# A change to a kernel

A Trainium2 kernel in raw Bass. Each change is traced through the code before it is run; then its result is given, and at the end why.

## The inputs

From the reference program:

~~~python
kernel_name = 'mk_lm_tower_d1_tok_ids512_r4_6e5a39'
~~~

The reference program's inputs, by name, type and shape:

~~~text
x: int32 [2, 1024]
mask_BS_i1_0: int32 [2, 1024]
itok_BS_0_999: int32 [2, 1024]
itok_BS_0_63: int32 [2, 1024]
mask_BS_i0_1: int32 [2, 1024]
mask_BS_b0_1: bool [2, 1024]
L0_tok_emb: float32 [128, 192]
L0_tok_Wq: float32 [2, 192, 192]
L0_tok_bq: float32 [2, 192]
L0_tok_Wk: float32 [2, 192, 192]
L0_tok_bk: float32 [2, 192]
L0_tok_Wv: float32 [2, 192, 192]
L0_tok_bv: float32 [2, 192]
L0_tok_Wo: float32 [2, 192, 192]
L0_tok_bo: float32 [2, 192]
L0_tok_W1: float32 [2, 768, 192]
L0_tok_b1: float32 [2, 768]
L0_tok_W2: float32 [2, 192, 768]
L0_tok_b2: float32 [2, 192]
L0_tok_g1: float32 [2, 192]
L0_tok_beta1: float32 [2, 192]
L0_tok_g2: float32 [2, 192]
L0_tok_beta2: float32 [2, 192]
L0_tok_gf: float32 [192]
L0_tok_betaf: float32 [192]
L0_tok_Wc: float32 [128, 192]
L0_tok_bc: float32 [128]
L0_attn_decay_logit: float32 [128]
L0_attn_W_out: float32 [128, 128]
L0_attn_b_out: float32 [128]
L0_attn_conv_w: float32 [128, 1, 5]
L0_attn_conv_b: float32 [128]
L0_attn_ln1_g: float32 [128]
L0_attn_ln1_b: float32 [128]
L0_attn_ln2_g: float32 [128]
L0_attn_ln2_b: float32 [128]
L0_attn_W1: float32 [256, 128]
L0_attn_b1: float32 [256]
L0_attn_W2: float32 [128, 256]
L0_attn_b2: float32 [128]
L0_ffn_Wg: float32 [128, 8]
L0_ffn_bg: float32 [8]
L0_ffn_W1: float32 [8, 128, 512]
L0_ffn_b1: float32 [8, 512]
L0_ffn_W2: float32 [8, 512, 128]
L0_ffn_b2: float32 [8, 128]
~~~

## The kernel

This version passes the check below. Parts that the changes do not touch are left out, as marked.

~~~python
from contextlib import ExitStack
import numpy as np
import concourse.bass as bass
from concourse import mybir
ALU = mybir.AluOpType
ACT = mybir.ActivationFunctionType
AX = mybir.AxisListType
F32 = mybir.dt.float32
BF16 = mybir.dt.bfloat16
F16 = mybir.dt.float16
I32 = mybir.dt.int32
U8 = mybir.dt.uint8
P = 128
B, T = 2, 1024
NB = T // P
CH = 512
NC = T // CH
BPC = CH // P
L, D, H, FF = 2, 192, 12, 768
DH = D // H
DLO, DHI = P, D - P
DM = 128
HID = 256
KC = 5
E, EH = 8, 512
EPS = 1e-5
BAND_OUT = -1e9
KB_HI, KB_LO = -9984.0, -16.0
Q_ROWS = ((0, 16, 32), (48, 64), (80,))
K_ROWS = ((0, 48, 80), (16, 64), (32,))
NPIECE = 96
R_BIAS = 96
R_FULL = 98
R_MAX = 100
K_NAT = 100
K_ALL = 103
VW = 3 * DH + 1
HH = H // 2
LEAD = 24
PV_LAG = 4
NT = (B * T + E * (P - 1)) // P
REGION = B * T + P
ROWS = E * REGION
RW = 2 * DM + 2
NO_TOKEN = float(1 << 30)
XBUF, WBUF, OBUF = 4, 3, 4
WB = EH + EH // P + DM
RT_BASE = 0
RT_STARTS = RT_BASE + E
RT_TILE = RT_STARTS + B * NB
RT_E = RT_TILE + NT
RT_TOKEN = RT_E + E
RT_PREFER = RT_TOKEN + NB
RT_WIDTH = RT_PREFER + E
SHARE = 6
RING = 6
U = NB * H
ROW = U - LEAD
def window(n):
    return [m for m in (n - 1, n, n + 1) if 0 <= m < NB]
def program(nc, x, pad, emb, wqkv, wo, w1, w2, rw, lnl, lnf, wc, ident, band, cols, decay, convw, wout, bo2,
            ln12, aw1, ab1, aw2, ab2, wg, bg, mwb, mw2, mb2, route, earlier, qrows, krows, out):
    with ExitStack() as ctx:
        def sb(name, shape, dt):
            return ctx.enter_context(nc.sbuf_tensor(name, shape, dt))
        work_sems = []
        def sem(name, work=True):
            s = ctx.enter_context(nc.semaphore(name))
            if work:
                work_sems.append(s)
            return s
        ps = [ctx.enter_context(nc.psum_tensor(f"bank{i}", [P, CH], F32)) for i in range(8)]
        psb = [p[:, :].bitcast(BF16) for p in ps]
        vst = sb("vst", [P, NB, H, VW], BF16)
        xa = sb("xa", [P, T], F32)
        xb = sb("xb", [P, T], F32)
        ata = sb("ata", [P, T], F32)
        atb = sb("atb", [P, T], F32)
        wqa = sb("wqa", [P, 3 * D], F32)
        wqb = sb("wqb", [P, 3 * D], F32)
        woa = sb("woa", [P, D], F32)
        wob = sb("wob", [P, D], F32)
        w1a = sb("w1a", [P, FF], F32)
        w1b = sb("w1b", [P, FF], F32)
        w2s = sb("w2s", [P, FF // P, D], F32)
        rwb = sb("rwb", [P, D], F32)
        lna = sb("lna", [P, 4], F32)
        lnb = sb("lnb", [P, 4], F32)
        lfa = sb("lfa", [P, 2], F32)
        lfb = sb("lfb", [P, 2], F32)
        wca = sb("wca", [P, DM], F32)
        wcb = sb("wcb", [P, DM], F32)
        embs = sb("embs", [P, D], F32)
        idf = sb("idf", [P, P], F32)
# ... lines 95 to 101 left out
        epst = sb("epst", [P, 1], F32)
# ... lines 103 to 124 left out
        stt_ = sb("bnst", [P, 4, 6], F32)
        mv = sb("mv", [P, 4, 2], F32)
        ve = sb("ve", [P, 4], F32)
        rstd = sb("rstd", [P, 4], F32)
        cst = sb("cst", [P, NB, 6], F32)
        cmv = sb("cmv", [P, 2, NB, 2], F32)
        cve = sb("cve", [P, 2, NB], F32)
        crs = sb("crs", [P, 2, NB], F32)
        zt = sb("zt", [P, 2, D], F32)
        dcol = sb("dcol", [P, 4], F32)
        cw = sb("cw", [P, KC], F32)
        diag = sb("diag", [P, KC, DM], F32)
        wos = sb("wos", [P, DM], F32)
        bo2s = sb("bo2s", [2, DM], F32)
        l12 = sb("l12", [P, 4], F32)
# ... lines 140 to 152 left out
        before = sb("before", [P, P], BF16)
# ... lines 154 to 160 left out
        zrow = sb("zrow", [P, RW], F32)
        xn = sb("xn", [P, T + KC - 1], F32)
        with ExitStack() as layers:
            def lsb(name, shape, dt):
                return layers.enter_context(nc.sbuf_tensor(name, shape, dt))
            stack = lsb("stack", [P, 2 * H, T], BF16)
            nat = lsb("nat", [P, NB, 2 * H, NPIECE], BF16)
            p32 = lsb("p32", [P, RING, 3 * P], F32)
            p1 = lsb("p1", [P, RING, 3 * P], F16)
            p2 = lsb("p2", [P, RING, 3 * P], F16)
            hid = lsb("hid", [P, FF // P, CH], F32)
        h0 = sb("h0", [P, T], F32)
        xm = sb("xm", [P, T], F32)
# ... lines 174 to 181 left out
        with ExitStack() as retention:
            def rsb(name, width):
                return retention.enter_context(nc.sbuf_tensor(name, [P, width], F32))[:, :]
            x1 = rsb("x1", T)
# ... lines 186 to 196 left out
        xs = nc.dram_tensor("xs", [ROWS, RW], F32, kind="Internal").ap()
        idsi = hid[:, 0:2, :].rearrange("p a b -> p (a b)").bitcast(I32)
        oneh = hid[:, 2:4, :].rearrange("p a b -> p (a b)")
        pfull = hid[0:H, 0:4, :].rearrange("p (i a) b -> p i (a b)", i=2)
        padw = (ata[0:1, :], atb[0:1, :])
        arrive = sem("arrive", False)
        go = sem("go", False)
        spare = sem("spare", False)
        const_in = sem("const_in", False)
        setup = sem("setup", False)
        scattered = sem("scattered", False)
        moe_own = sem("moe_own", False)
        xt_in = [sem(f"xt_in{i}", False) for i in range(XBUF)]
        w_copied = sem("w_copied", False)
        xt_mm = sem("xt_mm", False)
        xt_copied = sem("xt_copied", False)
        e_mm = sem("e_mm", False)
        e_relu = sem("e_relu", False)
        ey_mm = sem("ey_mm", False)
        o_ready = sem("o_ready", False)
        dest_ready = sem("dest_ready", False)
        o_out = [sem(f"o_out{i}", False) for i in range(OBUF)]
        stage = sem("stage")
        ids_in = sem("ids_in")
        pad_in = sem("pad_in")
        kb_out = sem("kb_out")
        rows_in = sem("rows_in")
        onehot_ready = sem("onehot_ready")
        emb_mm = sem("emb_mm")
        emb_cp = sem("emb_cp")
        dve_own = sem("dve_own")
# ... lines 228 to 230 left out
        wrest_in = sem("wrest_in")
# ... lines 232 to 273 left out
        og_ready = sem("og_ready")
        oc_mm = sem("oc_mm")
        oc_copied = sem("oc_copied")
        y_mm = sem("y_mm")
        y_stats = sem("y_stats")
        y_rstd = sem("y_rstd")
        z_ready = sem("z_ready")
        z_mm = sem("z_mm")
        ln_out = sem("ln_out")
        h_mm = sem("h_mm")
        h_relu = sem("h_relu")
        h0_kept = sem("h0_kept")
        h_sums = sem("h_sums")
# ... lines 287 to 303 left out
        ROUNDS = 1 + L + 1
        class Link:
            def __init__(self, eng, own):
                self.eng, self.own, self.count = eng, own, 0
            def link(self, ins):
                self.count += 1
                ins.then_inc(self.own, 1)
                self.eng.wait_ge(self.own, self.count)
            def mark(self, ins):
                self.count += 1
                ins.then_inc(self.own, 1)
                return self.count
            def restart(self):
                self.count = 0
        class Stages:
            def __init__(self, eng):
                self.eng, self.count = eng, 0
            def meet(self):
                self.arrive()
                self.pass_()
            def arrive(self):
                self.count += 1
                self.eng.drain().then_inc(stage, 1)
            def pass_(self):
                self.eng.wait_ge(stage, 4 * self.count)
            def restart(self):
                self.count = 0
        def end_round(eng, r, clears=False):
            eng.drain().then_inc(arrive, 1)
            eng.wait_ge(arrive, 5 * r + 5)
            eng.sem_inc(spare, 1)
            if clears:
                eng.sem_clear(range(first, last + 1))
            eng.drain().then_inc(go, 1)
            eng.wait_ge(go, 5 * r + 5)
            eng.sem_inc(spare, 1)
        def blk(n, k=1):
            return slice(n * P, (n + k) * P)
        def nat_bank(v):
            return ps[v % 4] if v < LEAD else ps[v % 2]
        def half(b):
            return slice(b * HH, (b + 1) * HH)
# ... lines 346 to 356 left out
        def _(sp):
            def load_qkv(l):
                w = wqkv[bass.ds(l, 1), :, :].rearrange("o k n -> (o k) n")
                sp.dma_start(wqa[:, :], w[0:DLO, :]).then_inc(wqkv_in, 16)
                sp.dma_start(wqb[0:DHI + 1, :], w[DLO:D + 1, :]).then_inc(wqkv_in, 16)
            def load_rest(l):
                o = wo[bass.ds(l, 1), :, :].rearrange("o k n -> (o k) n")
                a = w1[bass.ds(l, 1), :, :].rearrange("o k n -> (o k) n")
                b = w2[bass.ds(l, 1), :, :].rearrange("o k n -> (o k) n")
                r = rw[bass.ds(l, 1), :, :].rearrange("o k n -> (o k) n")
                g = lnl[bass.ds(l, 1), :, :].rearrange("o k n -> (o k) n")
                for dst, src in ((woa[:, :], o[0:DLO, :]), (wob[0:DHI + 1, :], o[DLO:D + 1, :]),
                                 (w1a[:, :], a[0:DLO, :]), (w1b[0:DHI + 1, :], a[DLO:D + 1, :]),
                                 (w2s[:, :, :], b.rearrange("(j p) n -> p j n", p=P)),
                                 (rwb[0:DHI + 1, :], r[DLO:D + 1, :]),
                                 (lna[:, :], g[0:DLO, :]), (lnb[0:DHI, :], g[DLO:D, :])):
                    sp.dma_start(dst, src).then_inc(wrest_in, 16)
            for dst, src in consts[:early]:
                sp.dma_start(dst, src).then_inc(const_in, 16)
            sp.wait_ge(const_in, 16 * len(consts))
            sp.sem_inc(setup, 1)
            sp.wait_ge(setup, 5)
            with sp.Fori(0, B) as b:
                sp.dma_start(idsi, x[bass.ds(b, 1), :].to_broadcast([P, T])).then_inc(ids_in, 16)
                sp.dma_start(padu[:, :], pad[bass.ds(b, 1), :]).then_inc(pad_in, 16)
                load_qkv(0)
                sp.wait_ge(ids_in, 16)
                sp.wait_ge(wqkv_in, 32)
                end_round(sp, b * ROUNDS)
                with sp.Fori(0, L) as l:
                    sp.dma_start(stack[R_BIAS:R_MAX, 0:H, :].rearrange("p h t -> p (h t)"), qrows).then_inc(rows_in, 16)
                    sp.dma_start(stack[R_MAX:K_ALL, H:2 * H, :].rearrange("p h t -> p (h t)"), krows).then_inc(rows_in, 16)
                    for h in range(H):
                        sp.dma_start(stack[R_BIAS:R_MAX, H + h, :], kbrow[0:1, :, :]).then_inc(kb_out, 16)
                    load_rest(l)
                    for n in range(NB):
# ... lines 393 to 399 left out
                    sp.wait_ge(wqkv_in, 32)
                    sp.wait_ge(wrest_in, 128)
                    end_round(sp, b * ROUNDS + 1 + l)
                sp.dma_start(mwbs[:, :, 0:EH + EH // P], mwb).then_inc(mw_in, 16)
                sp.dma_start(mw2s[:, :, :, :], mw2).then_inc(mw_in, 16)
                sp.dma_start(mwbs[:, :, EH + EH // P:WB], mb2.unsqueeze(0).to_broadcast([P, E, DM])).then_inc(mw_in, 16)
                sp.wait_ge(mw_in, 48)
                sp.wait_ge(tail_ready, 1)
                for e in range(E):
                    row = sp.value_load(tail[0:1, e:e + 1], min_val=0, max_val=ROWS - P)
                    sp.dma_start(xs[bass.ds(row, P), :], zrow[:, :]).then_inc(tail_out, 16)
                sp.wait_ge(tail_out, 16 * E)
                end_round(sp, b * ROUNDS + 1 + L)
            sp.wait_ge(scattered, 16 * B * NB)
            for i in range(NT):
                row = sp.value_load(toi[0:1, 1, i:i + 1], min_val=0, max_val=ROWS - P)
                if i >= XBUF:
                    sp.wait_ge(xt_mm, i - XBUF + 1)
                    sp.wait_ge(o_ready, i - XBUF + 1)
                    sp.wait_ge(dest_ready, i - XBUF + 1)
                sp.dma_start(xt[:, i % XBUF, :], xs[bass.ds(row, P), :]).then_inc(xt_in[i % XBUF], 16)
        @block.gpsimd
        def _(pool):
# ... lines 423 to 433 left out
            pool.sem_clear(pool_own)
            pool.wait_ge(const_in, 16 * len(consts))
            pool.drain().then_inc(setup, 1)
            pool.wait_ge(setup, 5)
            def rstd_of(j):
                pool.wait_ge(y_stats, j + 1)
                ch.link(nc.gpsimd.tensor_tensor(ve[:, j % 4:j % 4 + 1], mv[:, j % 4, 1:2], epst[:, :], ALU.add))
                nc.gpsimd.tensor_tensor(rstd[:, j % 4:j % 4 + 1], ve[:, j % 4:j % 4 + 1], colc[:, 3:4],
                                        ALU.pow).then_inc(y_rstd, 1)
            def rstd_of_half(j, w, c):
                cb = slice(c * BPC, (c + 1) * BPC)
                pool.wait_ge(c_stats, j + 1)
                ch.link(nc.gpsimd.tensor_tensor(cve[:, w, cb], cmv[:, w, cb, 1], epst[:, :].to_broadcast([P, BPC]), ALU.add))
                nc.gpsimd.tensor_tensor(crs[:, w, cb], cve[:, w, cb], colc[:, 3:4].to_broadcast([P, BPC]),
                                        ALU.pow).then_inc(c_rstd, 1)
            with pool.Fori(0, B) as b:
                end_round(pool, b * ROUNDS, True)
                with pool.Fori(0, L) as l:
                    ch.restart()
                    sg.restart()
                    sg.meet()
                    for s in range(U + 18):
                        u = s - 1
                        if 0 <= u < U and u % SHARE != SHARE - 1:
                            pool.wait_ge(p1_ready, u + 1)
                            if u >= RING:
                                pool.wait_ge(pv_mm, u - RING + 1)
                            w = len(window(u // H)) * P
                            nc.gpsimd.tensor_tensor(p2[:, u % RING, 0:w], p32[:, u % RING, 0:w], p1[:, u % RING, 0:w],
                                                    ALU.subtract).then_inc(p2_pool, 1)
                        n, r = divmod(s, H)
                        for g, at in ((0, 4), (1, 10)):
                            if r == at and n < NB:
                                k = 2 * n + g
                                if g == 0:
                                    pool.wait_ge(eg_ready, n + 1)
                                if k == 0:
                                    pool.wait_ge(v0_ready, 1)
                                if k >= 2:
                                    pool.wait_ge(comb, k - 1)
                                nc.gpsimd.tensor_tensor(
                                    pvt[:, g, 0, :, :], v0b[:, half(g), :],
                                    eg[:, n % 4, half(g)].unsqueeze(2).to_broadcast([P, HH, DH]),
                                    ALU.mult).then_inc(pvg_ready, 1)
                    sg.meet()
                    for j in range(2 * NB):
                        rstd_of(j)
                    sg.meet()
                    end_round(pool, b * ROUNDS + 1 + l, True)
                ch.restart()
                sg.restart()
                for j in range(NB):
                    rstd_of(j)
# ... lines 487 to 495 left out
                for c in range(NC):
                    pool.wait_ge(slot_ready, c + 1)
                    for n in range(c * BPC, (c + 1) * BPC):
                        nc.gpsimd.indirect_dma_start(
                            out=xs[:, :], out_offset=bass.IndirectOffsetOnAxis(ap=slot[:, n:n + 1], axis=0),
                            in_=trow[:, n, :], in_offset=None).then_inc(scattered, 16)
                end_round(pool, b * ROUNDS + 1 + L, True)
            flat = out.rearrange("b t m -> (b t) m")
            for i in range(NT):
                pool.wait_ge(dest_ready, i + 1)
                pool.wait_ge(o_ready, i + 1)
                nc.gpsimd.indirect_dma_start(
                    out=flat, out_offset=bass.IndirectOffsetOnAxis(ap=dest[:, i:i + 1], axis=0),
                    in_=ot[:, i % OBUF, :], in_offset=None, bounds_check=B * T - 1, oob_is_err=False).then_inc(o_out[i % OBUF], 16)
            for i in range(OBUF):
                pool.wait_ge(o_out[i], 16 * ((NT - 1 - i) // OBUF + 1))
        @block.scalar
        def _(act):
            sg = Stages(act)
            for dst, src in consts[early:]:
                act.dma_start(dst, src).then_inc(const_in, 16)
            act.wait_ge(const_in, 16 * len(consts))
            nc.scalar.activation(idb[:, :], idf[:, :], ACT.Copy)
# ... lines 519 to 521 left out
            def norm_out(j, k, dst, gb):
                act.wait_ge(z_mm, j + 1)
                bank = ps[4 + j % 2]
                for i, (d, (g, o)) in enumerate(zip(dst, gb)):
                    ins = nc.scalar.activation(d, bank[0:d.shape[0], i * P:(i + 1) * P], ACT.Identity, bias=o, scale=g)
                ins.then_inc(ln_out, 1)
            def norm_out_d(n):
                act.wait_ge(z_mm, NB + n + 1)
                nc.scalar.activation(xn[:, 2 + n * P:2 + (n + 1) * P], ps[4 + n % 2][:, 0:P], ACT.Identity,
                                     bias=l12[:, 1:2], scale=l12[:, 0:1]).then_inc(ln_out, 1)
            with act.Fori(0, B) as b:
# ... lines 533 to 638 left out
                for n in range(NB):
                    act.wait_ge(z_mm, 3 * NB + n + 1)
                    nc.scalar.activation(xm[:, blk(n)], ps[4 + n % 2][:, 0:P], ACT.Copy).then_inc(ln_out, 1)
                for c in range(NC):
# ... lines 643 to 662 left out
        def _(dve):
            ch = Link(dve, dve_own)
            sg = Stages(dve)
            dve.wait_ge(const_in, 16 * len(consts))
            for k in range(KC):
                nc.vector.tensor_scalar(diag[:, k, :], idf[:, :], cw[:, k:k + 1], None, ALU.mult)
            nc.vector.tensor_copy(seenb[:, :], base_of)
            dve.drain().then_inc(setup, 1)
            dve.wait_ge(setup, 5)
            def stats(j, src, wait=True):
                if wait:
                    dve.wait_ge(y_mm, j + 1)
                ch.link(nc.vector.bn_stats(stt_[:, j % 4, :], src))
                nc.vector.bn_aggr(mv[:, j % 4, :], stt_[:, j % 4, :]).then_inc(y_stats, 1)
            def normed(j, src, dst):
                dve.wait_ge(y_rstd, j + 1)
                return nc.vector.tensor_scalar(dst, src, mv[:, j % 4, 0:1], rstd[:, j % 4:j % 4 + 1],
                                               ALU.subtract, ALU.mult)
            def heads(t):
                return t.rearrange("p (h d) -> p h d", d=DH)
            with dve.Fori(0, B) as b:
                ch.restart()
                dve.wait_ge(ids_in, 16)
                nc.vector.tensor_scalar(oneh, idsi, colc[:, 0:1], None, ALU.is_equal).then_inc(onehot_ready, 1)
                dve.wait_ge(pad_in, 16)
                ch.link(nc.vector.tensor_copy(padw[0], padu[:, :].bitcast(U8)))
# ... lines 689 to 694 left out
                with dve.Fori(0, L) as l:
# ... lines 696 to 698 left out
                    nc.vector.tensor_scalar(wqb[0:DHI + 1, 0:D], wqb[0:DHI + 1, 0:D], 0.25, None,
                                            ALU.mult).then_inc(glob_ready, 1)
                    for n in range(NB):
                        r = heads(res[:, n % 2, :])
# ... lines 703 to 730 left out
                    for s in range(-LEAD, U + 18):
# ... lines 732 to 821 left out
                        if combine and cr == 2:
                            dve.wait_ge(dve_own, c_link)
                            if cn >= 2 and g == 0:
                                dve.wait_ge(at_mm, cn - 1)
                            nc.vector.tensor_tensor(
                                heads(att[:, cn % 2, :])[:, half(g), :], t[:, 3, :, :],
                                den[:, g, 1, :].unsqueeze(2).to_broadcast([P, HH, DH]), ALU.mult).then_inc(comb, 1)
                    sg.meet()
                    pend = []
                    for kind, i in SEQ_C:
                        if kind == "y":
                            stats(i, ps[i % 4][:, 0:D])
                            pend.append(i)
                        if kind == "z":
                            if i >= 2:
                                dve.wait_ge(z_mm, i - 1)
                            normed(i, ps[i % 4][:, 0:D], zt[:, i % 2, :]).then_inc(z_ready, 1)
                    sg.meet()
                    end_round(dve, b * ROUNDS + 1 + l)
                ch.restart()
                sg.restart()
                for j in range(NB + 1):
                    if j < NB:
                        stats(j, ps[j % 4][:, 0:D])
                    if j >= 1:
                        i = j - 1
                        if i >= 2:
                            dve.wait_ge(z_mm, i - 1)
                        normed(i, ps[i % 4][:, 0:D], zt[:, i % 2, :]).then_inc(z_ready, 1)
                sg.meet()
                ch.link(nc.vector.tensor_scalar(dcol[:, 2:3], dcol[:, 1:2], 1.0, None, ALU.add))
                ch.link(nc.vector.reciprocal(dcol[:, 3:4], dcol[:, 2:3]))
                ch.link(nc.vector.tensor_scalar(dcol[:, 2:3], dcol[:, 3:4], -1.0, 1.0, ALU.mult, ALU.add))
                def half_stats(w, c, src):
                    for n in range(c * BPC, (c + 1) * BPC):
                        ins = nc.vector.bn_stats(cst[:, n, :], src[:, blk(n)])
                    ch.link(ins)
                    for n in range(c * BPC, (c + 1) * BPC):
                        ins = nc.vector.bn_aggr(cmv[:, w, n, :], cst[:, n, :])
                    ins.then_inc(c_stats, 1)
                def c_normed(w, n, src, dst):
                    return nc.vector.tensor_scalar(dst, src[:, blk(n)], cmv[:, w, n, 0:1], crs[:, w, n:n + 1],
                                                   ALU.subtract, ALU.mult)
# ... lines 865 to 869 left out
                    for n in range(c * BPC, (c + 1) * BPC):
                        ins = c_normed(0, n, h0, x1[:, blk(n)])
                    ch.link(ins)
                    half_stats(1, c, x1)
                for n in range(NB):
                    dve.wait_ge(c_rstd, NC + n // BPC + 1)
                    if n >= 2:
                        dve.wait_ge(z_mm, NB + n - 1)
                    c_normed(1, n, x1, zt[:, n % 2, 0:DM]).then_inc(z_ready, 1)
                sg.meet()
                ch.link(nc.vector.tensor_scalar(d1, xn[:, 2:2 + T], dcol[:, 2:3], None, ALU.mult))
                nc.vector.tensor_tensor_scan(st, dcol[:, 3:4].to_broadcast([P, T]), d1, 0.0, ALU.mult,
                                             ALU.add).then_inc(s_ready, 1)
                for k in range(NB + 1):
                    if k < NB:
                        dve.wait_ge(y_mm, NB + k + 1)
                        ch.link(nc.vector.tensor_tensor(x1[:, blk(k)], ps[k % 4][:, 0:DM], x1[:, blk(k)], ALU.add))
                        stats(NB + k, x1[:, blk(k)], False)
                    if k >= 1:
                        n = k - 1
                        if n >= 2:
                            dve.wait_ge(z_mm, 2 * NB + n - 1)
                        normed(NB + n, x1[:, blk(n)], zt[:, n % 2, 0:DM]).then_inc(z_ready, 1)
                sg.meet()
                for c in range(NC):
                    cs = slice(c * CH, (c + 1) * CH)
                    dve.wait_ge(mlp_mm, c + 1)
                    ch.link(nc.vector.tensor_tensor(x1[:, cs], ps[c][:, :], x1[:, cs], ALU.add))
                    ch.link(nc.vector.tensor_tensor(trow[:, c * BPC:(c + 1) * BPC, DM:2 * DM],
# ... lines 899 to 907 left out
                    for n in range(c * BPC, (c + 1) * BPC):
                        nc.vector.tensor_scalar(trow[:, n, 0:DM], trow[:, n, DM:2 * DM], cmv[:, 0, n, 0:1],
                                                crs[:, 0, n:n + 1], ALU.subtract, ALU.mult).then_inc(z_ready, 1)
                nc.vector.tensor_copy(trow[:, :, 2 * DM + 1].bitcast(I32), token)
                nc.vector.tensor_scalar(token, token, float(T), None, ALU.add)
                def each(t):
                    return t.unsqueeze(1).to_broadcast([P, BPC, E])
# ... lines 915 to 951 left out
                def each_tile(t):
                    return t.unsqueeze(2).to_broadcast([P, NT, E])
                def each_e(t):
                    return t.unsqueeze(1).to_broadcast([P, NT, E])
# ... lines 956 to 977 left out
            for i in range(NT + 2):
                if i < NT:
# ... lines 980 to 982 left out
                    nc.vector.tensor_copy(wt[:, i % WBUF, :],
                                          mwbs[:, bass.ds(e, 1), :].rearrange("p o n -> p (o n)")).then_inc(w_copied, 1)
                    dve.wait_ge(xt_mm, i + 1)
                    nc.vector.tensor_tensor(dest[:, i:i + 1], xt[:, i % XBUF, RW - 1:RW].bitcast(I32), toi[:, 2, i:i + 1],
                                            ALU.bitwise_or).then_inc(dest_ready, 1)
                if i >= 2:
# ... lines 989 to 994 left out
                    nc.vector.scalar_tensor_tensor(ot[:, k % OBUF, :], yt[:, k % 2, :], xt[:, k % XBUF, 2 * DM:2 * DM + 1],
                                                   xt[:, k % XBUF, DM:2 * DM], ALU.mult, ALU.add).then_inc(o_ready, 1)
        @block.tensor
        def _(pe):
# ... lines 999 to 1002 left out
            pe.wait_ge(setup, 5)
            def ln_transpose(j, zc, width):
                pe.wait_ge(z_ready, zc + 1)
                if zc >= 2:
                    pe.wait_ge(ln_out, zc - 1)
                bank = ps[4 + zc % 2]
                ins = nc.tensor.transpose(bank[:, 0:P], zt[:, zc % 2, 0:P], idf[:, :])
                if width > P:
                    ins = nc.tensor.transpose(bank[0:width - P, P:2 * P], zt[:, zc % 2, P:width], idf[:, :])
                ins.then_inc(z_mm, 1)
            with pe.Fori(0, B) as b:
                pe.wait_ge(onehot_ready, 1)
                for c in range(NC):
                    mm(ps[2 * c][:, :], embs[:, 0:DLO], oneh[:, c * CH:(c + 1) * CH], start=True, stop=True)
                    mm(ps[2 * c + 1][0:DHI, :], embs[:, DLO:D], oneh[:, c * CH:(c + 1) * CH], start=True,
                       stop=True).then_inc(emb_mm, 1)
                end_round(pe, b * ROUNDS)
                with pe.Fori(0, L) as l:
# ... lines 1021 to 1155 left out
                    sg.meet()
                    pe.wait_ge(wrest_in, 128)
                    for kind, i in SEQ_C:
                        if kind == "y":
                            n = i % NB
                            if i >= 4:
                                pe.wait_ge(z_ready, i - 3)
                            y = ps[i % 4][:, 0:D]
                            if i < NB:
                                mm(y, ata[:, blk(n)], woa[:, :], start=True, stop=False)
                                mm(y, atb[0:DHI + 1, blk(n)], wob[0:DHI + 1, :], start=False, stop=False)
                                mm(ps[i % 4][:, 0:P], xa[:, blk(n)], idf[:, :], start=False, stop=False)
                                mm(ps[i % 4][:, P:D], xb[0:DHI, blk(n)], idf[0:DHI, 0:DHI], start=False,
                                   stop=True).then_inc(y_mm, 1)
                            else:
                                c = n // BPC
                                pe.wait_ge(h_relu, (c + 1) * (FF // P))
                                mm(y, xb[0:DHI + 1, blk(n)], rwb[0:DHI + 1, :], start=True, stop=False)
                                mm(ps[i % 4][:, 0:P], xa[:, blk(n)], idf[:, :], start=False, stop=False)
                                for m in range(FF // P):
                                    ins = mm(y, hid[:, m, blk(n % BPC)], w2s[:, m, :], start=False, stop=m == FF // P - 1)
                                ins.then_inc(y_mm, 1)
                        if kind == "tr":
                            ln_transpose(i, i, D)
                        if kind == "hid":
                            c, m = divmod(i, FF // P)
                            pe.wait_ge(ln_out, (c + 1) * BPC)
# ... lines 1183 to 1185 left out
                            mm(ps[6 + i % 2][:, :], w1a[:, m * P:(m + 1) * P], xa[:, cs], start=True, stop=False)
                            mm(ps[6 + i % 2][:, :], w1b[0:DHI + 1, m * P:(m + 1) * P], xb[0:DHI + 1, cs], start=False,
                               stop=True).then_inc(h_mm, 1)
                    sg.meet()
                    end_round(pe, b * ROUNDS + 1 + l)
                sg.restart()
                for n in range(NB + 2):
                    if n < NB:
                        if n >= 4:
                            pe.wait_ge(z_ready, n - 3)
                        mm(ps[n % 4][:, 0:P], xa[:, blk(n)], idf[:, :], start=True, stop=True)
                        mm(ps[n % 4][:, P:D], xb[0:DHI, blk(n)], idf[0:DHI, 0:DHI], start=True, stop=True).then_inc(y_mm, 1)
                    if n >= 2:
                        ln_transpose(n - 2, n - 2, D)
                sg.meet()
                for n in range(NB):
                    h_ps = ps[n // BPC][:, blk(n % BPC)]
                    mm(h_ps, xa[:, blk(n)], wca[:, :], start=True, stop=False)
                    ins = mm(h_ps, xb[0:DHI + 1, blk(n)], wcb[0:DHI + 1, :], start=False, stop=True)
                    if n % BPC == BPC - 1:
# ... lines 1206 to 1209 left out
                def convolve(n):
                    for k in range(KC):
                        mm(ps[n % 4][:, 0:DM], xn[:, n * P + k:(n + 1) * P + k], diag[:, k, :], start=k == 0, stop=False)
# ... lines 1213 to 1215 left out
                for n in range(NB + 2):
                    if n < NB:
                        y = ps[n % 4][:, 0:DM]
                        if n >= 4:
                            pe.wait_ge(z_ready, 2 * NB + n - 3)
                            convolve(n)
                        mm(y, st[:, blk(n)], wos[:, :], start=False, stop=False)
                        mm(y, ones[0:2, :], bo2s[:, :], start=False, stop=True).then_inc(y_mm, 1)
                    if n >= 2:
                        ln_transpose(0, 2 * NB + n - 2, DM)
# ... lines 1226 to 1254 left out
                def groups(c, a, z):
                    return ps[6 + c][:, (a - c * BPC) * E:(z - c * BPC) * E]
                def again(m, k):
                    return selb[:, m:m + 1, :].to_broadcast([P, k, E])
# ... lines 1259 to 1294 left out
    def y(i):
        seq.append(("y", i))
        if i >= 1:
            seq.append(("z", i - 1))
# ... lines 1299 to 1316 left out
SEQ_C = _seq_c()
_OUTS = [((2, 1024, 128), 'float32')]
def kernel(**inputs):
# ... lines 1320 to 1327 left out
    def cat(ws, bs):
        w = _np.concatenate([_np.transpose(g[t + n], (0, 2, 1)) for n in ws], axis=2)
        r = _np.concatenate([g[t + n][:, None, :] for n in bs], axis=2)
        return _np.concatenate([w, r], axis=1)
    def row(v):
        return v.reshape(1, -1)
    def columns(*vs):
        return _np.stack(vs, axis=-1)
    p, q = _np.arange(P)[:, None], _np.arange(P)[None, :]
    low = _np.where(q < p, BAND_OUT, 0.0).astype(_np.float32)
    high = _np.where(q > p, BAND_OUT, 0.0).astype(_np.float32)
    cols = _np.zeros((P, 4), _np.float32)
    cols[:, 0] = _np.arange(P)
    cols[0:NPIECE, 1] = 1.0
    cols[R_FULL:R_MAX, 2] = 1.0
    cols[:, 3] = -0.5
    eye = _np.eye(D, dtype=_np.float32)
    route = _np.zeros((P, RT_WIDTH), _np.float32)
    route[:, RT_BASE:RT_BASE + E] = REGION * _np.arange(E)
    route[:, RT_STARTS:RT_STARTS + B * NB] = P * _np.arange(B * NB)
    route[:, RT_TILE:RT_TILE + NT] = _np.arange(1, NT + 1)
    route[:, RT_E:RT_E + E] = _np.arange(E)
    route[:, RT_TOKEN:RT_TOKEN + NB] = P * _np.arange(NB)[None, :] + _np.arange(P)[:, None]
    route[:, RT_PREFER:RT_PREFER + E] = E - _np.arange(E)
    arrays = {
        "x": g["x"], "pad": g["mask_BS_b0_1"].view(_np.int32), "emb": g[t + "emb"],
        "wqkv": cat(["Wq", "Wk", "Wv"], ["bq", "bk", "bv"]), "wo": cat(["Wo"], ["bo"]), "w1": cat(["W1"], ["b1"]),
        "w2": _np.transpose(g[t + "W2"], (0, 2, 1)),
        "rw": _np.stack([_np.concatenate([eye, g[t + "b2"][l][None, :]]) for l in range(L)]),
        "lnl": columns(*(g[t + n] for n in ("g1", "beta1", "g2", "beta2"))),
        "lnf": columns(g[t + "gf"], g[t + "betaf"]),
        "wc": _np.concatenate([g[t + "Wc"].T, row(g[t + "bc"])]),
        "ident": _np.eye(P, dtype=_np.float32), "band": _np.stack([low, high], axis=1), "cols": cols,
        "decay": g[a + "decay_logit"].reshape(-1, 1), "convw": g[a + "conv_w"].reshape(DM, KC),
        "wout": g[a + "W_out"].T, "bo2": _np.stack([g[a + "b_out"], g[a + "conv_b"]]),
# ... lines 1363 to 1374 left out
    for name, v in arrays.items():
        v = _np.ascontiguousarray(v)
        held[f"in_{name}"] = v
        args.append(nc.dram_tensor(f"in_{name}", v.shape, _mybir.dt.from_np(v.dtype), kind="ExternalInput").ap())
    for i, (shape, dtype) in enumerate(_OUTS):
        args.append(nc.dram_tensor(f"out_{i}", shape, _mybir.dt.from_np(_np.dtype(dtype)), kind="ExternalOutput").ap())
# ... lines 1381 to 1384 left out
~~~

## The check

Each version is built for the chip and then run in the instruction-level simulator with its race detector on. The run must end, and the outputs must be finite and agree with the reference within bounds. A version can fail by a data race, a semaphore race, a deadlock, NaN or inf, wrong values, a read of memory that it has not written, or a refusal by the build. The simulator fills memory that was never written with NaN and refuses most reads of bytes that still belong to an earlier tile.

## Change 1, to the kernel above

~~~diff
--- before.py
+++ after.py
@@ -58,7 +58,7 @@
 ROW = U - LEAD
 def window(n):
     return [m for m in (n - 1, n, n + 1) if 0 <= m < NB]
-def program(nc, x, pad, emb, wqkv, wo, w1, w2, rw, lnl, lnf, wc, ident, band, cols, decay, convw, wout, bo2,
+def program(nc, x, xcol, pad, emb, wqkv, wo, w1, w2, lnr, lnl, lnf, wc, ident, band, cols, decay, convw, wout, bo2,
             ln12, aw1, ab1, aw2, ab2, wg, bg, mwb, mw2, mb2, route, earlier, qrows, krows, out):
     with ExitStack() as ctx:
         def sb(name, shape, dt):
@@ -83,7 +83,9 @@
         w1a = sb("w1a", [P, FF], F32)
         w1b = sb("w1b", [P, FF], F32)
         w2s = sb("w2s", [P, FF // P, D], F32)
-        rwb = sb("rwb", [P, D], F32)
+        lnrow = sb("lnrow", [P, 5, D], F32)
+        resid = sb("resid", [P, NB, D], F32)
+        idt = sb("idt", [P, NB], I32)
         lna = sb("lna", [P, 4], F32)
         lnb = sb("lnb", [P, 4], F32)
         lfa = sb("lfa", [P, 2], F32)
@@ -130,7 +132,7 @@
         cmv = sb("cmv", [P, 2, NB, 2], F32)
         cve = sb("cve", [P, 2, NB], F32)
         crs = sb("crs", [P, 2, NB], F32)
-        zt = sb("zt", [P, 2, D], F32)
+        zt = sb("zt", [P, 4, D], F32)
         dcol = sb("dcol", [P, 4], F32)
         cw = sb("cw", [P, KC], F32)
         diag = sb("diag", [P, KC, DM], F32)
@@ -164,7 +166,8 @@
             def lsb(name, shape, dt):
                 return layers.enter_context(nc.sbuf_tensor(name, shape, dt))
             stack = lsb("stack", [P, 2 * H, T], BF16)
-            nat = lsb("nat", [P, NB, 2 * H, NPIECE], BF16)
+            with ExitStack() as pieces:
+                nat = pieces.enter_context(nc.sbuf_tensor("nat", [P, NB, 2 * H, NPIECE], BF16))
             p32 = lsb("p32", [P, RING, 3 * P], F32)
             p1 = lsb("p1", [P, RING, 3 * P], F16)
             p2 = lsb("p2", [P, RING, 3 * P], F16)
@@ -203,6 +206,7 @@
         go = sem("go", False)
         spare = sem("spare", False)
         const_in = sem("const_in", False)
+        gathered = sem("gathered", False)
         setup = sem("setup", False)
         scattered = sem("scattered", False)
         moe_own = sem("moe_own", False)
@@ -218,6 +222,7 @@
         o_out = [sem(f"o_out{i}", False) for i in range(OBUF)]
         stage = sem("stage")
         ids_in = sem("ids_in")
+        idt_in = sem("idt_in")
         pad_in = sem("pad_in")
         kb_out = sem("kb_out")
         rows_in = sem("rows_in")
@@ -277,6 +282,7 @@
         y_mm = sem("y_mm")
         y_stats = sem("y_stats")
         y_rstd = sem("y_rstd")
+        resid_ready = sem("resid_ready")
         z_ready = sem("z_ready")
         z_mm = sem("z_mm")
         ln_out = sem("ln_out")
@@ -363,12 +369,12 @@
                 o = wo[bass.ds(l, 1), :, :].rearrange("o k n -> (o k) n")
                 a = w1[bass.ds(l, 1), :, :].rearrange("o k n -> (o k) n")
                 b = w2[bass.ds(l, 1), :, :].rearrange("o k n -> (o k) n")
-                r = rw[bass.ds(l, 1), :, :].rearrange("o k n -> (o k) n")
+                r = lnr[bass.ds(l, 1), :, :].to_broadcast([P, 5, D])
                 g = lnl[bass.ds(l, 1), :, :].rearrange("o k n -> (o k) n")
                 for dst, src in ((woa[:, :], o[0:DLO, :]), (wob[0:DHI + 1, :], o[DLO:D + 1, :]),
                                  (w1a[:, :], a[0:DLO, :]), (w1b[0:DHI + 1, :], a[DLO:D + 1, :]),
                                  (w2s[:, :, :], b.rearrange("(j p) n -> p j n", p=P)),
-                                 (rwb[0:DHI + 1, :], r[DLO:D + 1, :]),
+                                 (lnrow[:, :, :], r),
                                  (lna[:, :], g[0:DLO, :]), (lnb[0:DHI, :], g[DLO:D, :])):
                     sp.dma_start(dst, src).then_inc(wrest_in, 16)
             for dst, src in consts[:early]:
@@ -378,9 +384,11 @@
             sp.wait_ge(setup, 5)
             with sp.Fori(0, B) as b:
                 sp.dma_start(idsi, x[bass.ds(b, 1), :].to_broadcast([P, T])).then_inc(ids_in, 16)
+                sp.dma_start(idt[:, :], xcol[bass.ds(b, 1), :, :].rearrange("o p n -> (o p) n")).then_inc(idt_in, 16)
                 sp.dma_start(padu[:, :], pad[bass.ds(b, 1), :]).then_inc(pad_in, 16)
                 load_qkv(0)
                 sp.wait_ge(ids_in, 16)
+                sp.wait_ge(idt_in, 16)
                 sp.wait_ge(wqkv_in, 32)
                 end_round(sp, b * ROUNDS)
                 with sp.Fori(0, L) as l:
@@ -437,7 +445,6 @@
             pool.wait_ge(setup, 5)
             def rstd_of(j):
                 pool.wait_ge(y_stats, j + 1)
-                ch.link(nc.gpsimd.tensor_tensor(ve[:, j % 4:j % 4 + 1], mv[:, j % 4, 1:2], epst[:, :], ALU.add))
                 nc.gpsimd.tensor_tensor(rstd[:, j % 4:j % 4 + 1], ve[:, j % 4:j % 4 + 1], colc[:, 3:4],
                                         ALU.pow).then_inc(y_rstd, 1)
             def rstd_of_half(j, w, c):
@@ -446,7 +453,18 @@
                 ch.link(nc.gpsimd.tensor_tensor(cve[:, w, cb], cmv[:, w, cb, 1], epst[:, :].to_broadcast([P, BPC]), ALU.add))
                 nc.gpsimd.tensor_tensor(crs[:, w, cb], cve[:, w, cb], colc[:, 3:4].to_broadcast([P, BPC]),
                                         ALU.pow).then_inc(c_rstd, 1)
+            def residual(j):
+                k, n = divmod(j, NB)
+                pool.wait_ge(z_ready, j + 1)
+                ch.link(nc.gpsimd.tensor_tensor(resid[:, n, :], zt[:, j % 4, :], lnrow[:, 2 * k, :], ALU.mult))
+                nc.gpsimd.tensor_tensor(resid[:, n, :], resid[:, n, :], lnrow[:, 2 * k + 1, :],
+                                        ALU.add).then_inc(resid_ready, 1)
             with pool.Fori(0, B) as b:
+                pool.wait_ge(idt_in, 16)
+                for n in range(NB):
+                    nc.gpsimd.indirect_dma_start(
+                        out=resid[:, n, :], out_offset=None, in_=emb[:, :],
+                        in_offset=bass.IndirectOffsetOnAxis(ap=idt[:, n:n + 1], axis=0)).then_inc(gathered, 16)
                 end_round(pool, b * ROUNDS, True)
                 with pool.Fori(0, L) as l:
                     ch.restart()
@@ -476,8 +494,13 @@
                                     eg[:, n % 4, half(g)].unsqueeze(2).to_broadcast([P, HH, DH]),
                                     ALU.mult).then_inc(pvg_ready, 1)
                     sg.meet()
-                    for j in range(2 * NB):
-                        rstd_of(j)
+                    pool.wait_ge(wrest_in, 128)
+                    ch.link(nc.gpsimd.tensor_tensor(lnrow[:, 1, :], lnrow[:, 1, :], lnrow[:, 4, :], ALU.add))
+                    for kind, j in SEQ_C:
+                        if kind == "y":
+                            rstd_of(j)
+                        if kind == "z":
+                            residual(j)
                     sg.meet()
                     end_round(pool, b * ROUNDS + 1 + l, True)
                 ch.restart()
@@ -669,11 +692,10 @@
             nc.vector.tensor_copy(seenb[:, :], base_of)
             dve.drain().then_inc(setup, 1)
             dve.wait_ge(setup, 5)
-            def stats(j, src, wait=True):
-                if wait:
-                    dve.wait_ge(y_mm, j + 1)
+            def stats(j, src):
                 ch.link(nc.vector.bn_stats(stt_[:, j % 4, :], src))
-                nc.vector.bn_aggr(mv[:, j % 4, :], stt_[:, j % 4, :]).then_inc(y_stats, 1)
+                ch.link(nc.vector.bn_aggr(mv[:, j % 4, :], stt_[:, j % 4, :]))
+                nc.vector.tensor_scalar(ve[:, j % 4:j % 4 + 1], mv[:, j % 4, 1:2], EPS, None, ALU.add).then_inc(y_stats, 1)
             def normed(j, src, dst):
                 dve.wait_ge(y_rstd, j + 1)
                 return nc.vector.tensor_scalar(dst, src, mv[:, j % 4, 0:1], rstd[:, j % 4:j % 4 + 1],
@@ -827,27 +849,31 @@
                                 heads(att[:, cn % 2, :])[:, half(g), :], t[:, 3, :, :],
                                 den[:, g, 1, :].unsqueeze(2).to_broadcast([P, HH, DH]), ALU.mult).then_inc(comb, 1)
                     sg.meet()
-                    pend = []
                     for kind, i in SEQ_C:
+                        y = ps[i % 4][:, 0:D]
                         if kind == "y":
-                            stats(i, ps[i % 4][:, 0:D])
-                            pend.append(i)
+                            dve.wait_ge(y_mm, i + 1)
+                            if i >= NB:
+                                dve.wait_ge(resid_ready, i - NB + 1)
+                            ch.link(nc.vector.tensor_tensor(y, y, resid[:, i % NB, :], ALU.add))
+                            stats(i, y)
                         if kind == "z":
-                            if i >= 2:
-                                dve.wait_ge(z_mm, i - 1)
-                            normed(i, ps[i % 4][:, 0:D], zt[:, i % 2, :]).then_inc(z_ready, 1)
+                            if i >= 4:
+                                dve.wait_ge(z_mm, i - 3)
+                                dve.wait_ge(resid_ready, i - 3)
+                            normed(i, y, zt[:, i % 4, :]).then_inc(z_ready, 1)
                     sg.meet()
                     end_round(dve, b * ROUNDS + 1 + l)
                 ch.restart()
                 sg.restart()
                 for j in range(NB + 1):
                     if j < NB:
-                        stats(j, ps[j % 4][:, 0:D])
+                        stats(j, resid[:, j, :])
                     if j >= 1:
                         i = j - 1
-                        if i >= 2:
-                            dve.wait_ge(z_mm, i - 1)
-                        normed(i, ps[i % 4][:, 0:D], zt[:, i % 2, :]).then_inc(z_ready, 1)
+                        if i >= 4:
+                            dve.wait_ge(z_mm, i - 3)
+                        normed(i, resid[:, i, :], zt[:, i % 4, :]).then_inc(z_ready, 1)
                 sg.meet()
                 ch.link(nc.vector.tensor_scalar(dcol[:, 2:3], dcol[:, 1:2], 1.0, None, ALU.add))
                 ch.link(nc.vector.reciprocal(dcol[:, 3:4], dcol[:, 2:3]))
@@ -873,23 +899,23 @@
                     half_stats(1, c, x1)
                 for n in range(NB):
                     dve.wait_ge(c_rstd, NC + n // BPC + 1)
-                    if n >= 2:
-                        dve.wait_ge(z_mm, NB + n - 1)
-                    c_normed(1, n, x1, zt[:, n % 2, 0:DM]).then_inc(z_ready, 1)
+                    if n >= 4:
+                        dve.wait_ge(z_mm, NB + n - 3)
+                    c_normed(1, n, x1, zt[:, n % 4, 0:DM]).then_inc(z_ready, 1)
                 sg.meet()
                 ch.link(nc.vector.tensor_scalar(d1, xn[:, 2:2 + T], dcol[:, 2:3], None, ALU.mult))
                 nc.vector.tensor_tensor_scan(st, dcol[:, 3:4].to_broadcast([P, T]), d1, 0.0, ALU.mult,
                                              ALU.add).then_inc(s_ready, 1)
                 for k in range(NB + 1):
                     if k < NB:
-                        dve.wait_ge(y_mm, NB + k + 1)
+                        dve.wait_ge(y_mm, k + 1)
                         ch.link(nc.vector.tensor_tensor(x1[:, blk(k)], ps[k % 4][:, 0:DM], x1[:, blk(k)], ALU.add))
-                        stats(NB + k, x1[:, blk(k)], False)
+                        stats(NB + k, x1[:, blk(k)])
                     if k >= 1:
                         n = k - 1
-                        if n >= 2:
-                            dve.wait_ge(z_mm, 2 * NB + n - 1)
-                        normed(NB + n, x1[:, blk(n)], zt[:, n % 2, 0:DM]).then_inc(z_ready, 1)
+                        if n >= 4:
+                            dve.wait_ge(z_mm, 2 * NB + n - 3)
+                        normed(NB + n, x1[:, blk(n)], zt[:, n % 4, 0:DM]).then_inc(z_ready, 1)
                 sg.meet()
                 for c in range(NC):
                     cs = slice(c * CH, (c + 1) * CH)
@@ -1006,9 +1032,9 @@
                 if zc >= 2:
                     pe.wait_ge(ln_out, zc - 1)
                 bank = ps[4 + zc % 2]
-                ins = nc.tensor.transpose(bank[:, 0:P], zt[:, zc % 2, 0:P], idf[:, :])
+                ins = nc.tensor.transpose(bank[:, 0:P], zt[:, zc % 4, 0:P], idf[:, :])
                 if width > P:
-                    ins = nc.tensor.transpose(bank[0:width - P, P:2 * P], zt[:, zc % 2, P:width], idf[:, :])
+                    ins = nc.tensor.transpose(bank[0:width - P, P:2 * P], zt[:, zc % 4, P:width], idf[:, :])
                 ins.then_inc(z_mm, 1)
             with pe.Fori(0, B) as b:
                 pe.wait_ge(onehot_ready, 1)
@@ -1163,17 +1189,12 @@
                             y = ps[i % 4][:, 0:D]
                             if i < NB:
                                 mm(y, ata[:, blk(n)], woa[:, :], start=True, stop=False)
-                                mm(y, atb[0:DHI + 1, blk(n)], wob[0:DHI + 1, :], start=False, stop=False)
-                                mm(ps[i % 4][:, 0:P], xa[:, blk(n)], idf[:, :], start=False, stop=False)
-                                mm(ps[i % 4][:, P:D], xb[0:DHI, blk(n)], idf[0:DHI, 0:DHI], start=False,
-                                   stop=True).then_inc(y_mm, 1)
+                                mm(y, atb[0:DHI + 1, blk(n)], wob[0:DHI + 1, :], start=False, stop=True).then_inc(y_mm, 1)
                             else:
                                 c = n // BPC
                                 pe.wait_ge(h_relu, (c + 1) * (FF // P))
-                                mm(y, xb[0:DHI + 1, blk(n)], rwb[0:DHI + 1, :], start=True, stop=False)
-                                mm(ps[i % 4][:, 0:P], xa[:, blk(n)], idf[:, :], start=False, stop=False)
                                 for m in range(FF // P):
-                                    ins = mm(y, hid[:, m, blk(n % BPC)], w2s[:, m, :], start=False, stop=m == FF // P - 1)
+                                    ins = mm(y, hid[:, m, blk(n % BPC)], w2s[:, m, :], start=m == 0, stop=m == FF // P - 1)
                                 ins.then_inc(y_mm, 1)
                         if kind == "tr":
                             ln_transpose(i, i, D)
@@ -1189,14 +1210,8 @@
                     sg.meet()
                     end_round(pe, b * ROUNDS + 1 + l)
                 sg.restart()
-                for n in range(NB + 2):
-                    if n < NB:
-                        if n >= 4:
-                            pe.wait_ge(z_ready, n - 3)
-                        mm(ps[n % 4][:, 0:P], xa[:, blk(n)], idf[:, :], start=True, stop=True)
-                        mm(ps[n % 4][:, P:D], xb[0:DHI, blk(n)], idf[0:DHI, 0:DHI], start=True, stop=True).then_inc(y_mm, 1)
-                    if n >= 2:
-                        ln_transpose(n - 2, n - 2, D)
+                for n in range(NB):
+                    ln_transpose(n, n, D)
                 sg.meet()
                 for n in range(NB):
                     h_ps = ps[n // BPC][:, blk(n % BPC)]
@@ -1341,7 +1356,6 @@
     cols[0:NPIECE, 1] = 1.0
     cols[R_FULL:R_MAX, 2] = 1.0
     cols[:, 3] = -0.5
-    eye = _np.eye(D, dtype=_np.float32)
     route = _np.zeros((P, RT_WIDTH), _np.float32)
     route[:, RT_BASE:RT_BASE + E] = REGION * _np.arange(E)
     route[:, RT_STARTS:RT_STARTS + B * NB] = P * _np.arange(B * NB)
@@ -1350,10 +1364,10 @@
     route[:, RT_TOKEN:RT_TOKEN + NB] = P * _np.arange(NB)[None, :] + _np.arange(P)[:, None]
     route[:, RT_PREFER:RT_PREFER + E] = E - _np.arange(E)
     arrays = {
-        "x": g["x"], "pad": g["mask_BS_b0_1"].view(_np.int32), "emb": g[t + "emb"],
+        "x": g["x"], "xcol": g["x"].reshape(B, NB, P).transpose(0, 2, 1), "pad": g["mask_BS_b0_1"].view(_np.int32), "emb": g[t + "emb"],
         "wqkv": cat(["Wq", "Wk", "Wv"], ["bq", "bk", "bv"]), "wo": cat(["Wo"], ["bo"]), "w1": cat(["W1"], ["b1"]),
         "w2": _np.transpose(g[t + "W2"], (0, 2, 1)),
-        "rw": _np.stack([_np.concatenate([eye, g[t + "b2"][l][None, :]]) for l in range(L)]),
+        "lnr": _np.stack([g[t + n] for n in ("g1", "beta1", "g2", "beta2", "b2")], axis=1),
         "lnl": columns(*(g[t + n] for n in ("g1", "beta1", "g2", "beta2"))),
         "lnf": columns(g[t + "gf"], g[t + "betaf"]),
         "wc": _np.concatenate([g[t + "Wc"].T, row(g[t + "bc"])]),
~~~

### Trace

1. The diff, in order.
   - Signature: `xcol` is added and `rw` becomes `lnr`.
   - SBUF: `rwb` goes; `lnrow` [P,5,D], `resid` [P,NB,D] and `idt` [P,NB] arrive; `zt` grows from 2 to 4 slots.
   - `nat` moves into an inner `pieces` stack that closes before `p32`, `p1`, `p2`, `hid` are allocated.
   - Semaphores: `gathered` (not in the cleared set), `idt_in`, `resid_ready`.
   - SP: loads `lnrow` and `idt`, waits on `idt_in`.
   - Pool: `rstd_of` loses its add; `residual` is new; eight gathers per batch fill `resid`; a `lnrow` add and a `SEQ_C` loop are new.
   - DVE: `stats` makes `ve` itself; residual add in PSUM; final norm reads `resid`; `zt` index mod 4; tail `y_mm` counts restart at 1.
   - PE: transposes use `zc % 4`; identity and `rwb` matmuls removed; final-norm matmuls removed.
   - Host: `xcol`, `lnr` arrays, `eye` gone.

2. Space. `lnrow` is 5·192·4 = 3840 bytes, `resid` 8·192·4 = 6144, `idt` 32, `zt` +1536, less 768 for `rwb`: about +10.8 KB. Against that, `nat` (8·24·96·2 = 36864 bytes) is released early, and the later four take 9216+4608+4608+12288 = 30720 bytes. Growth is covered if released space is reused; the total cannot be formed from the printed lines.

3. `zt` slots. Does DVE overwrite a slot still in use? In a layer, `z` i=4 writes slot 0 after `z_mm` ≥ 1 and `resid_ready` ≥ 1, which are transpose 0 and residual 0. Middle, i=9: slot 1, waits 6 on both, so item 5 is finished. Last, i=15: slot 3, waits 12, item 11. In the tail, z counts start at 0, NB=8, 2·NB=16, all multiples of 4, so `n % 4` on DVE equals `zc % 4` on PE. First tail trips of each section follow an `sg.meet()`. The slots agree.

4. Order between Pool and DVE in `SEQ_C`. Could they wait on each other? The printed part of `_seq_c` issues y(i) then z(i-1). DVE y8 needs `resid_ready` ≥ 1; Pool's `residual(0)` needs `z_ready` ≥ 1 and comes after `rstd_of(1)`, both long before y8. Pool's `rstd_of(8)` comes after `residual(6)`, which needs z6, issued on DVE before y8. y15 needs `resid_ready` ≥ 8, residual 7, ahead of Pool's `rstd_of(15)` wait. Part of `_seq_c` is left out, but both engines walk the same list and these waits point backwards.

5. Accumulation. For i < 8 the group is `ata` with `start=True`, then `atb` with `stop=True`. For i ≥ 8, m=0 starts and m=5 stops. Bias `b2` formerly came through `rwb`; now Pool adds row 4 to row 1 of `lnrow` after `wrest_in` ≥ 128 (eight loads of 16). `resid` for k=0 becomes z·g1 + (beta1 + b2). For k=1 it is z·g2 + beta2, the next layer's input. The sums match. The in-place add has one PSUM input and one SBUF input, legal on VectorE. PE reuses bank i%4 only after `z_ready` ≥ i-3, after DVE's last read of it.

6. Removed waits. In the tail `stats(j, ..., wait=True)` waited `y_mm`; those matmuls are gone too, and DVE now reads `resid` written in the last layer, ordered by Pool's `sg.meet()` drain. Tail `y_mm` then counts k+1 from zero, matching PE's eight increments. `ve` is written by DVE with its links before `y_stats`. These hold.

7. The new gathers. `pool.wait_ge(idt_in, 16)`, then for n = 0..7 an `indirect_dma_start` with `out=resid[:, n, :]` and `.then_inc(gathered, 16)`. `gathered` reaches 128 in the first batch, 256 in the second. Who waits for it? The first reader is DVE in layer 0, y0: `dve.wait_ge(y_mm, 1)`, then `tensor_tensor(y, y, resid[:, 0, :], ALU.add)`; the `resid_ready` wait applies only from i ≥ 8. In the whole diff `gathered` appears twice: its declaration and that increment. It is a new name, so omitted unchanged lines cannot wait on it.

8. Does another edge cover it? Pool then runs `end_round`, with `eng.drain().then_inc(arrive, 1)`. The drain is Pool's and a DMA is moved by the SDMA engines; no printed line says whether that drain waits for it. The Trainium skill's DMA page gives the completion semaphore at its full count as what shows that data has landed. SP's waits cover `ids_in`, `idt_in`, `wqkv_in`, none of them the gather. So, unless Pool's drain waits for the gathers, `resid[:, n, :]` written by DMA and read by DVE are unordered for n = 0..7. Elapsed attention time makes stale bytes unlikely but supplies no order.
   The same question recurs: Pool's `residual(0)` write follows DVE's y0 read, which by itself is no ordering against the DMA either; and in batch 1 SP reloads `idt` with no wait on `gathered` between it and batch 0's gathers reading it.

9. The `nat` overlay. `p32` would take nat's first 9216 bytes (n = 0, 1 at 4608 bytes each), `p1` n = 2, `p2` n = 3, `hid` the rest. `nat_bank` treats `v >= LEAD` separately and the DVE loop runs `s` from -24, but `nat_bank` picks a PSUM bank and does not show when `nat` is read. `idsi`, `oneh` and `pfull` live in `hid` too. The lines that read and write `nat` are left out, so whether the lifetimes truly overlap stays undecided and is not needed for the verdict.

10. Weighing. Values, slot counts and waits of the residual path hold. The missing wait on `gathered` is met at layer 0's first residual add, on every schedule, and a race detector that tracks DMA completion by semaphores should report it as unordered access to `resid`. The possible overlay of `nat` would be the same class. The forecast is a data race.

Verdict before the run: it fails with a data race (chance of passing: 6 in 100).

### Result

The version passed the check.

## Why change 1 passed

A near version deadlocked:

~~~text
DeadlockException: Deadlock detected!
simulate(): machine quiescent with 33 timeline(s) still parked — deadlock:
  core 0 I-1248: parked on SemWait { wait: SyncWait { sync_type: semaphore, id: 185, ant_name: Some("y_stats"), wait_mode: sem_ge_imm, wait_value: Some(9), wait_reg: None }, receive_overhead_ns: 35 }
  core 0 I-2174: parked on SemWait { wait: SyncWait { sync_type: semaphore, id: 189, ant_name: Some("z_mm"), wait_mode: sem_ge_imm, wait_value: Some(17), wait_reg: None }, receive_overhead_ns: 8 }
[cut]
~~~

From that version to this one:

~~~diff
--- before.py
+++ after.py
@@ -909,5 +909,5 @@
                 for k in range(NB + 1):
                     if k < NB:
-                        dve.wait_ge(y_mm, NB + k + 1)
+                        dve.wait_ge(y_mm, k + 1)
                         ch.link(nc.vector.tensor_tensor(x1[:, blk(k)], ps[k % 4][:, 0:DM], x1[:, blk(k)], ALU.add))
                         stats(NB + k, x1[:, blk(k)])
~~~

The easiest place to break is the tail's `y_mm` count. The final norm's PE matmuls, which ended in `.then_inc(y_mm, 1)` eight times, are removed; DVE now reads `resid[:, j, :]`. Only the convolution loop's eight `y_mm` increments remain in the tail, so the wait must be `dve.wait_ge(y_mm, k + 1)`: k=0 wants 1, k=4 wants 5, k=7 wants 8.

The near version kept `NB + k + 1`, so k=0 wanted 9. PE stops earlier: at n=2 it has made three increments, then `ln_transpose(0, 2 * NB + n - 2, DM)` waits for `z_ready` 17, which DVE gives only after that wait. The message fits: `y_stats` 9 is Pool's `rstd_of(8)`, and `z_mm` 17 is likely ScalarE's, whose lines are left out. The rule comes from the code: a wait must not exceed the increments that can precede it.

For the gathers, nothing printed waits on `gathered` by name. Pool's `drain()` in `end_round` stands between them and the readers, and about a layer's attention work. The run reported no race; why is not printed. On a chip it is not run: the skill's DMA page makes the full completion count the proof that data has landed, so the pass settles nothing there.

The trace in hindsight. Step 10 went wrong as a forecast: "a race detector that tracks DMA completion by semaphores should report it". The facts of step 7 stand, but step 10 assumed that the checker treats Pool's `eng.drain().then_inc(arrive, 1)` as no order for a DMA issued from Pool. No printed line states its rule either way, and the result shows it did not object. The passing version still has no wait on `gathered` by name, and the `idt` reload named in step 8. The printed code showed the drain and the meetings between gather and reader, which should have lowered the certainty put in "on every schedule".

The place that decided the near version got one sentence in step 6, which is right: eight increments against `k + 1`. It did not try the old count or PE's stop at n=2.

Step 9 says `hid` takes the rest of `nat`. Taking its packing, 18432 bytes remain and `hid` has 12288, so 6144 lie beyond it.

To carry over. When a change removes a block that increments a semaphore, recount every later absolute wait on it. When nobody waits on the completion semaphore of a DMA issued from Pool, look for Pool's `drain()` and the meetings between it and its reader before forecasting a race.
